# A change to a kernel

A Trainium2 kernel in raw Bass. Each change is traced through the code before it is run; then its result is given, and at the end why.

## The inputs

The reference program's inputs, by name, type and shape:

~~~text
x: float32 [4096, 128]
adj: float32 [4096, 4096]
L0_gnn_weight: float32 [128, 128]
L0_gnn_bias: float32 [128]
L1_gnn_W: float32 [128, 128]
L1_gnn_b: float32 [128]
L2_gnn_W_in: float32 [128, 128]
L2_gnn_W_out: float32 [128, 128]
L3_gnn_W1: float32 [128, 128]
L3_gnn_b1: float32 [128]
L3_gnn_W2: float32 [128, 128]
L3_gnn_b2: float32 [128]
~~~

## The kernel

This version passes the check below. Parts that the changes do not touch are left out, as marked.

~~~python
from contextlib import ExitStack
import numpy as np
import concourse.bass as bass
from concourse import mybir
from concourse.alu_op_type import AluOpType as ALU
F32 = mybir.dt.float32
F32R = mybir.dt.float32r
U32 = mybir.dt.uint32
ACT = mybir.ActivationFunctionType
AX_X = mybir.AxisListType.X
P = 128
N = 4096
NK = N // P
HALF = N // 2
HK = NK // 2
BANK = 512
GROUP = 4
NG = NK // GROUP
BODY = 8
PEELED = 16
LOOPS = (NK - PEELED) // BODY
EARLY = 12
AHEAD_HI, AHEAD_LO = 4, 2
RAW, HI, LO = 4, 4, 2
KEPT = (4, 9)
QUARTER = HK // 4
TOPK = 4
MIN_NORM = 1e-15
MAX_NORM = float(np.float32(1.0) - np.float32(0.004))
CLIP = float(np.float32(1.0 - 1e-7))
ARTANH_MAX_NORM = float(np.arctanh(MAX_NORM))
LN_EPS = 1e-5
DIST_EPS = 1e-10
SWEEPS = [("T", 0, 0, "ball"), ("T", 1, 0, "ball"),
# ... lines 35 to 40 left out
NS = len(SWEEPS)
LAST = NS - 2
SUMMED = (0, 1, 6, 7)
WHOLE = [KEPT] + 11 * [KEPT] + [range(EARLY), (1, 3, 4, 7, 9, 11)]
for _s in range(NS):
    assert all(t < PEELED - RAW for t in WHOLE[_s])
KINDS = ["enter", "none"] + [s[3] for s in SWEEPS]
WEIGHT = {"ball": "ident", "swish": "swish", "swish_norm": "swish", "columns": "out",
          "rows": "in", "embed": "embed", "last": "last"}
YT, NAT, NEAR = ([f"{n}{q}" for q in range(4)] for n in ("yT", "nat", "near"))
NORM_V = ["stats", "diff", "msum", "vsum", "dsq", "var", "vareps", "rstd", "shift"]
ARTANH_V = ["plus", "minus", "inv", "ratio", "sq", "p1", "p2", "p3", "p4", "small", "gap", "pick", "artanh"]
STEPS = {
    "enter": {
        "v": [n + "0" for n in NORM_V] + [n + "1" for n in NORM_V] + ["hT0", "hT1", "hh", "hh_sum", "mb0", "mb_sum0", "mb1", "mb_sum1", "floor", "h_clip"]
        + ["h_" + n for n in ARTANH_V]
        + ["hn_inv", "arg", "arg2", "cap", "mx_inv", "q", "q_sq", "x2", "xy", "xy1", "top", "left", "x2y2",
           "den", "den_floor", "den_inv", "top_q", "a", "c", "ax2", "cxy", "m_half", "m_part", "cc", "m_sum",
           "m_guard", "m_floor", "m_clip"]
        + ["m_" + n for n in ARTANH_V] + ["m_inv2", "m_scale", "a_out", "c_out", "out0", "out1"],
        "a": ["std0", "h0", "std1", "h1", "h_sq0", "mx_sq0", "mx_sq1", "norms", "h_ln", "tanh", "m_norm", "m_ln",
              "cb0", "cb1"],
        "p": ["hT0", "hT1", "mx0", "mx1"]},
    "none": {"v": [], "a": [], "p": []},
    "ball": {
        "v": ["s_sum", "s_floor", "s_inv", "s_scale", "u_norm", "u_floor", "u_inv", "u_scale", "scale", "res"]
        + NORM_V,
        "a": YT + ["s_sq", "relu", "relu_sq", "norms", "u_tanh", "std", "out"], "p": NAT},
    "swish": {"v": ["biased"], "a": YT + ["out"], "p": NAT},
    "swish_norm": {"v": ["biased", "res"] + NORM_V, "a": YT + ["swish", "std", "out"], "p": NAT},
    "columns": {"v": ["sum", "pos", "masked", "one", "safe", "inv", "res"], "a": YT, "p": NAT},
    "rows": {"v": ["sum", "pos", "masked", "one", "safe", "inv", "dinv", "res"] + NORM_V
# ... lines 73 to 77 left out
PSUM_READ = {"ball": ("a", "relu_sq"), "swish": ("v", "biased"),
             "swish_norm": ("v", "biased"), "columns": ("v", "res"), "rows": ("v", "res"),
             "embed": ("v", "z3"), "last": ("v", "out3")}
OPERAND = {"ball": ("a", "out"), "swish": ("a", "out"),
           "swish_norm": ("a", "out"), "rows": ("a", "out")}
OPERAND_OF = {2: 0, 4: 2, 6: 4, 8: 4, 10: 8}
WHEN = {
# ... lines 85 to 94 left out
NEAR_AT = {}
# ... lines 96 to 101 left out
GV = ["neg", "eps", "sum", "total", "dlast", "scale", "operand", "places"]
GA = ["dist", "weight", "root"]
ZP = ["zT0", "zT1", "sq0", "sq1"]
ZA = ["hi0", "sq0", "hi1", "sq1", "row0", "row1"]
ZV = ["lo0", "lo1", "row0", "row1", "neg", "zero"]
def step_counts():
    at = {}
    for who in "vap":
        n = 0
        for e, kind in enumerate(KINDS):
            at[who, e, "begin"] = n
            for name in STEPS[kind][who]:
                n += 1
                at[who, e, name] = n
            at[who, e, "end"] = n
    return at
def graph_layers(nc, x, adj, adj_t, w_ball_t, b_ball, w_swish, b_swish, w_in, w_out, w_embed, b_embed,
# ... lines 119 to 121 left out
    for s, (mat, _, _, _) in enumerate(SWEEPS):
# ... lines 123 to 138 left out
    with ExitStack() as ctx:
        def sb(name, shape, dt=F32):
            return ctx.enter_context(nc.sbuf_tensor(name, shape, dt))
        def sem(name):
            return ctx.enter_context(nc.semaphore(name))
# ... lines 144 to 147 left out
        operand = [sb("operand0", [P, NK, P]), sb("operand1", [P, NK, P])]
        res = sb("res", [P, NK, P])
        work = sb("work", [P, 2, HALF])
        yT, scr = work[:, 0, :], work[:, 1, :]
        split_x = sb("split_x", [P, 2, GROUP, 2, P], F32R)
        weights = {n: sb("weight_" + n, [P, P]) for n in ("ident", "ball", "swish", "in", "out", "embed", "last")}
        bias = {n: sb("bias_" + n, [P, P]) for n in ("ball", "swish", "embed", "last")}
        ball_bias = sb("ball_bias", [P, P])
        bb = sb("bb", [P, 8])
        stats = sb("stats", [P, NK, 6])
        SMALL = 40
# ... lines 159 to 180 left out
        rows = operand[1]
        near_rows = operand[1][:, 0:HK, :].rearrange("p (r t) f -> p r t f", t=TOPK)
        near_sum = operand[1][:, HK:NK, :]
        ps = ctx.enter_context(nc.psum_tensor("ps", [P, 8, BANK], F32))
        def by_tile(ap):
            return ap.rearrange("p (k f) -> p k f", f=P)
        def flat(ap):
            return ap.rearrange("p k f -> p (k f)")
        def acc(half):
            return flat(ps[:, 4 * half:4 * half + 4, :])
        def nat(half):
            return by_tile(acc(half))
        BANKS = [slice(q * BANK, (q + 1) * BANK) for q in range(4)]
        def half_of(buf, half):
            return buf[:, half * HK:(half + 1) * HK]
        def per_node(v):
            return v.unsqueeze(2).broadcast_to([P, HK, P])
        def per_feature(v):
            return v[:, :].unsqueeze(1).broadcast_to([P, HK, P])
        def sink(i):
            return hi[:, i, :]
        def flat2(buf):
            return buf[:, :, :].rearrange("p a n -> p (a n)")
# ... lines 204 to 206 left out
        const_in = sem("const_in")
        CONSTS = 11
# ... lines 209 to 213 left out
        setup_v, setup_a, setup_g = sem("setup_v"), sem("setup_a"), sem("setup_g")
# ... lines 215 to 228 left out
        def wait(eng, who, e, name):
            if at[who, e, name] > 0:
                eng.wait_ge(step[who], at[who, e, name])
        class Steps:
            def __init__(self, eng, who):
                self.eng, self.who, self.count = eng, who, 0
            def did(self, e, name, ins):
                assert at[self.who, e, name] == self.count + 1, (KINDS[e], name)
                self.count += 1
                ins.then_inc(step[self.who], 1)
            def own(self):
                self.eng.wait_ge(step[self.who], self.count)
        class Woven:
            def __init__(self, steps):
                self.steps, self.behind = steps, 0
                if steps is not None:
                    self.behind = next(steps, None)
            def after(self, t):
                while self.behind is not None and self.steps is not None and self.behind <= t:
                    self.behind = next(self.steps, None)
            def finish(self):
                self.after(NK)
        def apart(eng):
            eng.sem_inc(waited)
        def wait_operand(eng, s, half):
            if s >= LAST:
                eng.wait_ge(gv, len(GV) * NG)
                return
            if s < 2:
                wait(eng, "v", 0, f"out{half}")
                return
            e = OPERAND_OF[s - s % 2] + half + 2
            who, name = OPERAND[KINDS[e]]
            wait(eng, who, e, name)
        def wait_tile(eng, s, t, i=0):
            if (s, t) not in ring_no:
                eng.wait_ge(kept_in[SWEEPS[s][1]][KEPT.index(t)], 16)
            else:
                r = ring_no[s, t]
                eng.wait_ge(raw_in[r % RAW], 16 * (r // RAW + 1) + 16 * (BODY // RAW) * i)
        def loaded(s, t):
            if (s, t) not in ring_no:
                return kept_tiles[:, SWEEPS[s][1], KEPT.index(t), :]
            return raw[:, ring_no[s, t] % RAW, :]
        def slot_free(eng, s, t, i, no, tiles, depth):
            if no >= depth:
                before = tiles[no - depth] if t < PEELED else NK * s + t - depth
                eng.wait_ge(tile_done, before + 1 + BODY * i)
# ... lines 277 to 287 left out
            def store_rows(g, i=0):
                sp.wait_ge(gv, len(GV) * g + GV.index("operand") + 1 + 2 * len(GV) * i)
                apart(sp)
                if g >= 2:
                    sp.wait_ge(rows_out[g % 2], 16 * (g // 2) + 16 * i)
                apart(sp)
                k = bass.ds(GROUP * g + 2 * GROUP * i, GROUP)
                sp.dma_start(rows_view[:, k, :], operand[0][:, k, :]).then_inc(rows_out[g % 2], 16)
            for s, (mat, half, _, _) in enumerate(SWEEPS):
                src = {"T": adj_t, "A": adj}[mat]
                def load(t, i=0):
                    r = ring_no[s, t]
                    if r >= RAW:
                        before = tile_at[r - RAW] if t < PEELED else NK * s + t - RAW
                        s_, t_ = before // NK, before % NK
                        if t_ in WHOLE[s_]:
                            sp.wait_ge(tile_done, before + 1)
                        else:
                            sp.wait_ge(lo_ready, lo_no[s_, t_] + 1 + BODY * i)
                    sp.dma_start(raw[:, r % RAW, :],
                                 src[bass.ds((t + BODY * i) * P, P), half * HALF:(half + 1) * HALF]
                                 ).then_inc(raw_in[r % RAW], 16)
                if s == LAST:
                    def load_next(j, i):
                        sp.wait_ge(tile_done, NK * s + j + 1 + RAW * i)
                        r = ring_no[s, j]
                        sp.dma_start(raw[:, r % RAW, :],
                                     src[bass.ds((RAW + j + RAW * i) * P, P), half * HALF:(half + 1) * HALF]
                                     ).then_inc(raw_in[r % RAW], 16)
# ... lines 317 to 350 left out
        def _(act):
            steps = Steps(act, "a")
            did = steps.did
            def v(i):
                return sm[:, i, 0:HK]
            def w(i):
                return sm[:, i, :]
            def begin(e):
                for who in "vp":
                    wait(act, who, e, "begin")
                if e > 0:
                    steps.own()
            def normalise(e, dst, name, when):
                yield next(when)
                wait(act, "v", e, "vareps")
                did(e, "std", nc.scalar.activation(v(6), v(5), ACT.Sqrt))
                for k in range(HK):
                    if k % QUARTER == 0:
                        yield next(when)
                    if k == 0:
                        wait(act, "v", e, "shift_d" if KINDS[e] == "rows" else "shift")
                    ins = nc.scalar.activation(dst[:, k, :], res[:, e % 2 * HK + k, :], ACT.Relu,
                                               scale=sm[:, 7, k:k + 1], bias=sm[:, 8, k:k + 1])
                did(e, name, ins)
            def square_sums(e, name, dst, src, sums, when=None, ready=None):
                for k in range(HK):
                    if when is not None and k % QUARTER == 0:
                        yield next(when)
                    if ready is not None and k % QUARTER == 0:
                        ready(k // QUARTER)
                    ins = nc.scalar.activation(dst[:, k, :], src[:, k, :], ACT.Square, accum_out=sums[:, k:k + 1])
                did(e, name, ins)
                steps.own()
            def epilogue(e):
# ... lines 385 to 419 left out
                elif kind == "embed":
                    yield from square_sums(e, "z_sq", by_tile(yT), half_of(z, half), half_of(z_sq, half), when,
                                           lambda q: wait(act, "v", e, f"leaky{q}"))
                if kind in ("ball", "swish_norm", "rows"):
                    dst = operand[0 if kind == "rows" else 1]
                    yield from normalise(e, half_of(dst, half), "out", when)
            def hi_part(s, t, i=0):
                mat, half, _, _ = SWEEPS[s]
                n, tile = hi_no[s, t], loaded(s, t)
                wait_tile(act, s, t, i)
                slot_free(act, s, t, i, n, hi_tile, HI)
                if s in SUMMED:
                    sums = {"T": col_part, "A": row_part}[mat]
                    nc.scalar.activation(hi[:, n % HI, :], tile, ACT.Identity,
                                         accum_out=sums[:, half, bass.ds(t + BODY * i, 1)]).then_inc(hi_ready, 1)
                else:
                    nc.scalar.copy(hi[:, n % HI, :], tile).then_inc(hi_ready, 1)
            def enter():
                for h in range(2):
                    wait(act, "v", 0, f"vareps{h}")
                    did(0, f"std{h}", nc.scalar.activation(half_of(w(6), h), half_of(w(5), h), ACT.Sqrt))
                    wait(act, "v", 0, f"shift{h}")
                    for k in range(h * HK, (h + 1) * HK):
                        ins = nc.scalar.activation(rows[:, k, :], res[:, k, :], ACT.Relu,
                                                   scale=sm[:, 7, k:k + 1], bias=sm[:, 8, k:k + 1])
                    did(0, f"h{h}", ins)
                steps.own()
                for _ in square_sums(0, "h_sq0", by_tile(sink(0)), half_of(rows, 0), w(9)[:, 0:HK]):
                    pass
                for h in range(2):
                    wait(act, "p", 0, f"mx{h}")
                    for _ in square_sums(0, f"mx_sq{h}", by_tile(sink(1 + h)), nat(h), half_of(w(10), h)):
                        pass
                wait(act, "v", 0, "hh_sum")
                did(0, "norms", nc.scalar.activation(sm[:, 11:13, :], sm[:, 9:11, :], ACT.Sqrt))
                wait(act, "v", 0, "h_ratio")
                did(0, "h_ln", nc.scalar.activation(w(19), w(18), ACT.Ln))
                wait(act, "v", 0, "arg2")
                did(0, "tanh", nc.scalar.activation(w(27), w(26), ACT.Tanh))
                hi_part(0, 0)
                hi_part(0, 1)
                wait(act, "v", 0, "m_guard")
                did(0, "m_norm", nc.scalar.activation(w(11), w(9), ACT.Sqrt))
                wait(act, "v", 0, "m_ratio")
                did(0, "m_ln", nc.scalar.activation(w(19), w(18), ACT.Ln))
                wait(act, "v", 0, "c_out")
                for h in range(2):
                    for k in range(h * HK, (h + 1) * HK):
                        ins = nc.scalar.activation(by_tile(flat2(work))[:, k, :], ball_bias[:], ACT.Copy,
                                                   scale=sm[:, 32, k:k + 1])
                    did(0, f"cb{h}", ins)
                hi_part(0, 2)
                hi_part(0, 3)
            act.wait_ge(const_in, 16 * CONSTS)
            nc.scalar.activation(ball_bias[:], bias["ball"][:], ACT.Square, accum_out=bb[:, 0:1]).then_inc(setup_a, 1)
            act.wait_ge(setup_a, 1)
            nc.scalar.activation(bb[:, 1:2], bb[:, 0:1], ACT.Sqrt).then_inc(setup_a, 1)
            act.wait_ge(setup_v, 1)
            nc.scalar.activation(bb[:, 3:4], bb[:, 2:3], ACT.Tanh).then_inc(setup_a, 1)
            act.wait_ge(setup_v, 4)
            nc.scalar.activation(scr[:, 0:P], ball_bias[:], ACT.Square, accum_out=bb[:, 6:7]).then_inc(setup_a, 1)
            act.wait_ge(setup_a, 4)
            enter()
            def scale_near(k, i=0):
                r = k % GROUP
                act.wait_ge(fetched[r], 16 * TOPK * (k // GROUP + 1) + 16 * TOPK * i)
                apart(act)
                for t in range(TOPK):
                    ins = nc.scalar.activation(near_rows[:, r, t, :], near_rows[:, r, t, :], ACT.Copy,
                                               scale=near_w[:, bass.ds(k + GROUP * i, 1), t])
                ins.then_inc(near_scaled, 1)
            for s, (mat, half, src, kind) in enumerate(SWEEPS):
                if s == LAST:
                    def make_zT(h):
                        act.wait_ge(zp, ZP.index(f"zT{h}") + 1)
                        if h == 0:
                            act.wait_ge(tile_done, NK * s)
                        nc.scalar.copy(zT[:, 0, h * HALF:(h + 1) * HALF], acc(h)).then_inc(za, 1)
                        nc.scalar.activation(raw[:, h, :], acc(h), ACT.Square).then_inc(za, 1)
                    tail = epilogue(s + 1)
                    next(tail)
# ... lines 501 to 505 left out
                    for h in range(2):
                        act.wait_ge(zp, ZP.index(f"sq{h}") + 1)
                        nc.scalar.copy(sq_row[:, h * HALF:(h + 1) * HALF], acc(h)).then_inc(za, 1)
                    def weigh(g, i):
                        act.wait_ge(gv, len(GV) * g + GV.index("eps") + 1 + 2 * len(GV) * i)
                        nc.scalar.activation(gd[:, g % 2, :, :], gd[:, g % 2, :, :], ACT.Sqrt).then_inc(ga, 1)
                        act.wait_ge(ga, len(GA) * g + 1 + 2 * len(GA) * i)
                        k = bass.ds(GROUP * g + 2 * GROUP * i, GROUP)
                        nc.scalar.activation(near_w[:, k, :], gd[:, g % 2, :, :], ACT.Exp, scale=-0.5).then_inc(ga, 1)
                    def root(g, i):
                        act.wait_ge(gv, len(GV) * g + GV.index("total") + 1 + 2 * len(GV) * i)
                        nc.scalar.activation(gs[:, g % 2, 1, :], gs[:, g % 2, 0, :], ACT.Sqrt).then_inc(ga, 1)
                    def leave(g, i=0):
                        for r in range(GROUP):
# ... lines 520 to 542 left out
                def split_group(g, i=0):
                    if GROUP * g < PEELED:
                        wait_operand(act, s, g // (NG // 2))
                    n = sx_no[s, g]
                    if n >= 2:
                        before = sx_end[n - 2] if GROUP * g < PEELED else NK * s + GROUP * (g - 1)
                        act.wait_ge(tile_done, before + BODY * i)
                    nc.scalar.copy(split_x[:, n % 2, :, 0, :], operand[src][:, bass.ds(GROUP * g + BODY * i, GROUP), :]
                                   ).then_inc(sx_hi, 1)
# ... lines 552 to 576 left out
        def _(dve):
            steps = Steps(dve, "v")
            def v(i):
                return sm[:, i, 0:HK]
            def w(i):
                return sm[:, i, :]
            def did(e, name, ins):
                steps.did(e, name, ins)
                steps.own()
            def row_sum(dst, src):
                return nc.vector.tensor_reduce(dst, src, AX_X, ALU.add)
            def begin(e):
                for who in "ap":
                    wait(dve, who, e, "begin")
            def norm_stats(e, tiles, v, when, part=""):
                for i, k in enumerate(tiles):
                    if i % QUARTER == 0:
                        yield next(when, None)
                    ins = nc.vector.bn_stats(stats[:, i, :], res[:, k, :])
                st = stats[:, 0:len(tiles), :]
                did(e, "stats" + part, ins)
                did(e, "diff" + part, nc.vector.tensor_tensor(v(0), st[:, :, 1], st[:, :, 4], ALU.subtract))
                did(e, "msum" + part, nc.vector.tensor_tensor(v(1), st[:, :, 1], st[:, :, 4], ALU.add))
                did(e, "vsum" + part, nc.vector.tensor_tensor(v(2), st[:, :, 2], st[:, :, 5], ALU.add))
                did(e, "dsq" + part, nc.vector.tensor_tensor(v(3), v(0), v(0), ALU.mult))
                did(e, "var" + part, nc.vector.scalar_tensor_tensor(v(4), v(3), P / 4.0, v(2), ALU.mult, ALU.add))
                did(e, "vareps" + part, nc.vector.tensor_scalar(v(5), v(4), 1.0 / P, LN_EPS, ALU.mult, ALU.add))
                yield next(when, None)
                wait(dve, "a", e, "std" + part)
                did(e, "rstd" + part, nc.vector.reciprocal(v(7), v(6)))
                did(e, "shift" + part, nc.vector.scalar_tensor_tensor(v(8), v(1), -0.5, v(7), ALU.mult, ALU.mult))
                if KINDS[e] == "rows":
                    half = e % 2
                    did(e, "rstd_d" + part, nc.vector.tensor_tensor(v(7), v(7), half_of(dinv, half), ALU.mult))
                    did(e, "shift_d" + part, nc.vector.tensor_tensor(v(8), v(8), half_of(dinv, half), ALU.mult))
# ... lines 612 to 623 left out
                did(e, pre + "gap", nc.vector.scalar_tensor_tensor(w(23), w(19), -0.5, w(21), ALU.mult, ALU.add))
                did(e, pre + "pick", nc.vector.tensor_tensor(w(23), w(23), w(22), ALU.mult))
                did(e, pre + "artanh", nc.vector.scalar_tensor_tensor(dst, w(19), 0.5, w(23), ALU.mult, ALU.add))
            def lo_part(s, t, i=0):
                n, n_hi = lo_no[s, t], hi_no[s, t]
                dve.wait_ge(hi_ready, n_hi + 1 + BODY * i)
                slot_free(dve, s, t, i, n, lo_tile, LO)
                nc.vector.tensor_tensor(lo[:, n % LO, :], loaded(s, t), hi[:, n_hi % HI, :].bitcast(F32), ALU.subtract
                                        ).then_inc(lo_ready, 1)
            def enter():
                for h in range(2):
                    dve.wait_ge(x_in[h], 16)
                    for _ in norm_stats(0, range(h * HK, (h + 1) * HK), lambda i: half_of(w(i), h), iter(()), str(h)):
                        pass
                for h in range(2):
                    wait(dve, "p", 0, f"hT{h}")
                    did(0, f"hT{h}", nc.vector.tensor_copy(work[:, h, :], acc(h)))
                pad = [flat(half_of(operand[0], h)) for h in range(2)]
                did(0, "hh", nc.vector.tensor_tensor(by_tile(pad[1]), half_of(rows, 1), half_of(rows, 1), ALU.mult))
                did(0, "hh_sum", row_sum(half_of(w(9), 1), by_tile(pad[1])))
                for h in range(2):
                    wait(dve, "a", 0, f"mx_sq{h}")
                    did(0, f"mb{h}", nc.vector.tensor_tensor(by_tile(pad[h]), nat(h), per_feature(ball_bias), ALU.mult))
                    did(0, f"mb_sum{h}", row_sum(half_of(w(13), h), by_tile(pad[h])))
                wait(dve, "a", 0, "norms")
                did(0, "floor", nc.vector.tensor_scalar(sm[:, 11:13, :], sm[:, 11:13, :], MIN_NORM, None, ALU.max))
                did(0, "h_clip", nc.vector.tensor_scalar(w(14), w(11), CLIP, None, ALU.min))
                artanh_h = w(24)
                artanh(0, "h_", w(14), artanh_h)
                did(0, "hn_inv", nc.vector.reciprocal(w(25), w(11)))
                did(0, "arg", nc.vector.tensor_tensor(w(25), w(25), w(12), ALU.mult))
                did(0, "arg2", nc.vector.tensor_tensor(w(26), w(25), artanh_h, ALU.mult))
                wait(dve, "a", 0, "tanh")
                did(0, "cap", nc.vector.tensor_scalar(w(27), w(27), MAX_NORM, None, ALU.min))
                did(0, "mx_inv", nc.vector.reciprocal(w(28), w(12)))
# ... lines 659 to 679 left out
                lo_part(0, 0)
                wait(dve, "a", 0, "m_norm")
                did(0, "m_floor", nc.vector.tensor_scalar(w(11), w(11), MIN_NORM, None, ALU.max))
                did(0, "m_clip", nc.vector.tensor_scalar(w(14), w(11), MAX_NORM, None, ALU.min))
# ... lines 684 to 696 left out
            def add_rows(half, src, scale, when, ready=None, done=None):
                for k in range(HK):
                    if k % QUARTER == 0:
                        yield next(when)
                    if ready is not None and k % QUARTER == 0:
                        ready(k // QUARTER)
                    ins = nc.vector.scalar_tensor_tensor(res[:, half * HK + k, :], src[:, k, :], scale[:, k:k + 1],
                                                         res[:, half * HK + k, :], ALU.mult, ALU.add)
                    if done is not None and k % QUARTER == QUARTER - 1:
                        done(k // QUARTER, ins)
                return ins
            def inverse_sums(e, parts, total):
                did(e, "sum", nc.vector.tensor_tensor(total[:], parts[:, 0, :], parts[:, 1, :], ALU.add))
                did(e, "pos", nc.vector.tensor_scalar(pos[:], total[:], 0.0, None, ALU.is_gt))
                did(e, "masked", nc.vector.tensor_tensor(inv_sum[:], total[:], pos[:], ALU.mult))
                did(e, "one", nc.vector.tensor_scalar(one[:], pos[:], -1.0, 1.0, ALU.mult, ALU.add))
                did(e, "safe", nc.vector.tensor_tensor(inv_sum[:], inv_sum[:], one[:], ALU.add))
                did(e, "inv", nc.vector.reciprocal(inv_sum[:], inv_sum[:]))
            def epilogue(e):
# ... lines 716 to 721 left out
                if kind == "ball":
                    wait(dve, "a", e, "s_sq")
                    did(e, "s_sum", row_sum(v(9), by_tile(scr)))
                    yield next(when)
                    wait(dve, "a", e, "norms")
                    did(e, "s_floor", nc.vector.tensor_scalar(v(13), v(11), MIN_NORM, None, ALU.max))
                    did(e, "s_inv", nc.vector.reciprocal(v(14), v(13)))
# ... lines 729 to 757 left out
                elif kind == "embed":
                    for k in range(HK):
                        q = k // QUARTER
                        if k % QUARTER == 0:
                            if q > 0:
                                yield next(when)
                            wait(dve, "p", e, f"nat{q}")
                        n_ = half * HK + k
                        ins = nc.vector.scalar_tensor_tensor(by_tile(scr)[:, k, :], nat(half)[:, k, :], dinv[:, n_:n_ + 1],
# ... lines 767 to 771 left out
                                z[:, n_ + 1 - QUARTER:n_ + 1, :], part, 0.1, part, ALU.mult, ALU.max))
                elif kind == "last":
                    did(e, "biased", nc.vector.tensor_tensor(half_of(res, half), half_of(res, half),
                                                             per_feature(bias["last"]), ALU.add))
                    yield from add_rows(half, nat(half), half_of(dlast, half), when,
                                        lambda q: wait(dve, "p", e, f"nat{q}"),
                                        lambda q, ins: did(e, f"out{q}", ins))
                if kind in ("ball", "swish_norm", "rows"):
                    yield from norm_stats(e, range(half * HK, (half + 1) * HK), v, when)
            dve.wait_ge(setup_a, 2)
            nc.vector.tensor_scalar(bb[:, 2:3], bb[:, 1:2], MIN_NORM, None, ALU.max).then_inc(setup_v, 1)
            dve.wait_ge(setup_v, 1)
            nc.vector.reciprocal(bb[:, 4:5], bb[:, 2:3]).then_inc(setup_v, 1)
            dve.wait_ge(setup_v, 2)
            dve.wait_ge(setup_a, 3)
            nc.vector.scalar_tensor_tensor(bb[:, 5:6], bb[:, 3:4], MAX_NORM, bb[:, 4:5], ALU.min, ALU.mult).then_inc(setup_v, 1)
            dve.wait_ge(setup_v, 3)
            nc.vector.tensor_scalar(ball_bias[:], bias["ball"][:], bb[:, 5:6], None, ALU.mult).then_inc(setup_v, 1)
            dve.wait_ge(setup_v, 4)
            dve.wait_ge(setup_a, 4)
            enter()
            def sum_near(k, i=0):
                if k == HK:
                    wait(dve, "p", NS, "near3")
                near = near_rows[:, k % GROUP, :, :]
                dve.wait_ge(near_scaled, k + 1 + GROUP * i)
                nc.vector.tensor_tensor(near[:, 0:2, :], near[:, 0:2, :], near[:, 2:4, :], ALU.add).then_inc(near_done, 1)
                dve.wait_ge(near_done, 2 * k + 1 + 2 * GROUP * i)
                nc.vector.tensor_tensor(near_sum[:, bass.ds(k % HK + GROUP * i, 1), :], near[:, 0:1, :], near[:, 1:2, :],
                                        ALU.add).then_inc(near_done, 1)
            for s, (mat, half, src, kind) in enumerate(SWEEPS):
                if s == LAST:
# ... lines 804 to 810 left out
                    for h in range(2):
                        dve.wait_ge(za, ZA.index(f"row{h}") + 1)
                        row = sq_row[32:64, h * HALF:(h + 1) * HALF]
                        nc.vector.tensor_tensor(row, acc(h)[32:64, :], row.bitcast(F32), ALU.subtract).then_inc(zv, 1)
                    wait(dve, "a", s + 1, "z_sq")
                    nc.vector.tensor_scalar(neg_sq[:], z_sq[:], -1.0, None, ALU.mult).then_inc(zv, 1)
                    dve.wait_ge(zv, ZV.index("row1") + 1)
                    nc.vector.memset(acc(0), 0.0).then_inc(zv, 1)
                    def settle_a(g, i):
                        b, base = g % 2, len(GV) * g + 2 * len(GV) * i
                        dve.wait_ge(ranked, 2 * GROUP * (g + 1) + 4 * GROUP * i)
                        nc.vector.tensor_scalar(gd[:, b, :, :], top[:, b, :, 0:TOPK], 0.0, -1.0, ALU.min, ALU.mult).then_inc(gv, 1)
                        dve.wait_ge(gv, base + 1)
                        nc.vector.tensor_scalar(gd[:, b, :, :], gd[:, b, :, :], DIST_EPS, None, ALU.add).then_inc(gv, 1)
                    def settle_b(g, i):
                        b, base = g % 2, len(GV) * g + 2 * len(GV) * i
                        k = bass.ds(GROUP * g + 2 * GROUP * i, GROUP)
                        dve.wait_ge(ga, len(GA) * g + GA.index("weight") + 1 + 2 * len(GA) * i)
                        row_sum(gs[:, b, 0, :], near_w[:, k, :]).then_inc(gv, 1)
                        dve.wait_ge(gv, base + 3)
                        nc.vector.tensor_tensor(gs[:, b, 0, :], gs[:, b, 0, :], deg[:, k], ALU.add).then_inc(gv, 1)
                    def settle_c(g, i):
# ... lines 833 to 835 left out
                        dve.wait_ge(ga, len(GA) * g + GA.index("root") + 1 + 2 * len(GA) * i)
                        nc.vector.reciprocal(dlast[:, k], gs[:, b, 1, :]).then_inc(gv, 1)
                        dve.wait_ge(gv, base + 5)
                        nc.vector.tensor_tensor(gs[:, b, 2, :], dlast[:, k], droot[:, k], ALU.mult).then_inc(gv, 1)
# ... lines 840 to 845 left out
                    def rank(g, i=0):
                        for r in range(GROUP):
# ... lines 848 to 851 left out
                            apart(dve)
                            nc.vector.max(top[:, g % 2, r, :], dist[k % 2][:, :]).then_inc(ranked, 1)
                            dve.wait_ge(ranked, 2 * k + 1 + 4 * GROUP * i)
                            apart(dve)
# ... lines 856 to 869 left out
                def split_group(g, i=0):
                    n = sx_no[s, g]
                    dve.wait_ge(sx_hi, n + 1 + (BODY // GROUP) * i)
                    nc.vector.tensor_tensor(split_x[:, n % 2, :, 1, :], operand[src][:, bass.ds(GROUP * g + BODY * i, GROUP), :],
                                            split_x[:, n % 2, :, 0, :].bitcast(F32), ALU.subtract).then_inc(sx_lo, 1)
# ... lines 875 to 896 left out
        def _(pool):
# ... lines 898 to 902 left out
            def stage(g, i=0):
                if g >= 2:
                    pool.wait_ge(zz_done, 4 * GROUP * (g - 1) + 8 * GROUP * i)
                cols = bass.ds(GROUP * P * g + 2 * GROUP * P * i, GROUP * P)
                for part in range(2):
                    ins = nc.gpsimd.tensor_copy(split_x[:, g % 2, :, part, :], by_tile(zT[:, part, cols].bitcast(F32)))
                ins.then_inc(z_staged, 1)
            def stage_x(i):
                pool.wait_ge(gv, len(GV) + len(GV) * i)
                pool.wait_ge(tile_done, NK * LAST + RAW * i)
                nc.gpsimd.tensor_copy(early_x[:], operand[0][:, bass.ds(RAW * i, RAW), :]).then_inc(x_staged, 1)
            pool.wait_ge(setup_g, 4)
            pool.wait_ge(zv, 2)
# ... lines 916 to 933 left out
        def _(pe):
            steps = Steps(pe, "p")
            def epilogue(e):
# ... lines 937 to 941 left out
                if kind == "last":
                    pe.wait_ge(near_done, 2 * HK * (half + 1))
                    for k in range(HK):
                        ins = nc.tensor.matmul(nat(half)[:, k, :], near_sum[:, k, :], weights["ident"][:],
# ... lines 946 to 949 left out
                for k in range(HK):
                    if k % QUARTER == 0:
                        wait(pe, "a", e, f"yT{k // QUARTER}")
                    ins = nc.tensor.matmul(nat(half)[:, k, :], by_tile(yT)[:, k, :], weights[WEIGHT[kind]][:],
                                           start=True, stop=True, skip_group_check=True)
                    if k % QUARTER == QUARTER - 1:
                        steps.did(e, f"nat{k // QUARTER}", ins)
            pe.wait_ge(const_in, 16 * CONSTS)
            for h in range(2):
                wait(pe, "a", 0, f"h{h}")
                for k in range(HK):
                    ins = nc.tensor.transpose(nat(h)[:, k, :], rows[:, h * HK + k, :], weights["ident"][:])
                steps.did(0, f"hT{h}", ins)
            for h in range(2):
                wait(pe, "v", 0, f"hT{h}")
                for k in range(HK):
                    ins = nc.tensor.matmul(nat(h)[:, k, :], by_tile(work[:, h, :])[:, k, :], weights["ball"][:],
                                           start=True, stop=True)
                steps.did(0, f"mx{h}", ins)
            for s, (mat, half, src, kind) in enumerate(SWEEPS):
                if s == LAST:
                    for h in range(2):
                        if h == 1:
                            for _ in epilogue(s + 1):
                                pass
                        for k in range(HK):
                            if h == 0 and k == 0:
                                wait(pe, "v", s, "leaky3")
                            if h == 1 and k % QUARTER == 0:
                                wait(pe, "v", s + 1, f"leaky{k // QUARTER}")
                            ins = nc.tensor.transpose(nat(h)[:, k, :], z[:, h * HK + k, :], weights["ident"][:])
                        ins.then_inc(zp, 1)
                    pe.wait_ge(setup_g, 4)
                    for h in range(2):
                        pe.wait_ge(za, ZA.index(f"sq{h}") + 1)
                        pe.wait_ge(zv, h + 1)
                        for b in range(4):
                            ins = nc.tensor.matmul(ps[:, 4 * h + b, :], pick_half[:], raw[:, h, b * BANK:(b + 1) * BANK],
                                                   start=True, stop=True)
                        ins.then_inc(zp, 1)
                    pe.wait_ge(zv, ZV.index("row1") + 1)
                    pe.wait_ge(za, len(ZA))
                    def early(j, i):
                        r = ring_no[s, j]
                        pe.wait_ge(x_staged, 1 + i)
                        pe.wait_ge(raw_in[r % RAW], 16 * (r // RAW + 1) + 16 * i)
                        for b in range(4):
                            ins = nc.tensor.matmul(ps[:, b, :], early_x[:, j, :], raw[:, r % RAW, b * BANK:(b + 1) * BANK],
                                                   start=False, stop=True, skip_group_check=True)
                        ins.then_inc(tile_done, 1)
                    def distances(g, i=0):
                        pe.wait_ge(z_staged, g + 1 + 2 * i)
                        for r in range(GROUP):
                            k = GROUP * g + r
                            for c in range(4):
                                n = 4 * k + c
                                if n >= 2:
                                    pe.wait_ge(zz_out, n - 1 + 8 * GROUP * i)
                                for b in (2 * c, 2 * c + 1):
                                    cols, bank = slice(b * BANK, (b + 1) * BANK), ps[:, 4 + b % 4, :]
# ... lines 1010 to 1018 left out
                    distances(1)
                    pe.wait_ge(zv, ZV.index("zero") + 1)
                    with pe.Fori(0, NG // 2 - 1) as i:
                        distances(2, i)
                        distances(3, i)
                if s < 2:
                    wait(pe, "v", 0, f"out{s}")
                elif s > LAST:
                    pe.wait_ge(zz_out, 4 * NK)
                elif s < LAST:
                    who, name = PSUM_READ[KINDS[s]]
                    wait(pe, who, s, name)
                def products(t, i=0):
                    if t in WHOLE[s]:
                        wait_operand(pe, s, t // HK)
                        wait_tile(pe, s, t)
                        if s in SUMMED:
                            pe.wait_ge(hi_ready, hi_no[s, t] + 1)
                        parts = ((operand[src][:, t, :], loaded(s, t)),)
                    else:
                        n = sx_no[s, t // GROUP]
                        pe.wait_ge(sx_lo, n + 1 + (BODY // GROUP) * i)
                        pe.wait_ge(hi_ready, hi_no[s, t] + 1 + BODY * i)
                        pe.wait_ge(lo_ready, lo_no[s, t] + 1 + BODY * i)
# ... lines 1043 to 1060 left out
def kernel(x, adj, L0_gnn_weight, L0_gnn_bias, L1_gnn_W, L1_gnn_b, L2_gnn_W_in, L2_gnn_W_out,
# ... lines 1062 to 1071 left out
    args = [nc.dram_tensor(n, a.shape, F32, kind="ExternalInput").ap() for n, a in arrays.items()]
    rows_dram = nc.dram_tensor("rows", (N, P), F32, kind="Internal").ap()
    out = nc.dram_tensor("out", (N, P), F32, kind="ExternalOutput").ap()
# ... lines 1075 to 1078 left out
~~~

## The check

Each version is built for the chip and then run in the instruction-level simulator with its race detector on. The run must end, and the outputs must be finite and agree with the reference within bounds. A version can fail by a data race, a semaphore race, a deadlock, NaN or inf, wrong values, a read of memory that it has not written, or a refusal by the build. The simulator fills memory that was never written with NaN and refuses most reads of bytes that still belong to an earlier tile. The race detector takes semaphore waits and drains, with what follows from them, as order. Queue order serves between TensorE's matmuls and transposes, except in the row-tile case below; on another engine it does not order a compute instruction's write after an earlier compute instruction's read, whatever the distance. It also counts as data races, when nothing orders them, two engines on one PSUM bank and 32-partition quadrant, reads included; two matmuls from different row tiles of one tiling mode into one bank and quadrant; and two Pool instructions in which different Q7 cores both read or both write the same 16 partitions, the cores being counted from each operand's start partition. A wait on an engine's compute instruction covers its earlier compute instructions. Most reads of SBUF or PSUM bytes last written under another tensor's name are refused, padding included.

## Change 1, to the kernel above

~~~diff
--- before.py
+++ after.py
@@ -1,4 +1,5 @@
 from contextlib import ExitStack
+from itertools import repeat
 import numpy as np
 import concourse.bass as bass
 from concourse import mybir
@@ -52,15 +53,16 @@
 ARTANH_V = ["plus", "minus", "inv", "ratio", "sq", "p1", "p2", "p3", "p4", "small", "gap", "pick", "artanh"]
 STEPS = {
     "enter": {
-        "v": [n + "0" for n in NORM_V] + [n + "1" for n in NORM_V] + ["hT0", "hT1", "hh", "hh_sum", "mb0", "mb_sum0", "mb1", "mb_sum1", "floor", "h_clip"]
+        "v": [n + "0" for n in NORM_V] + [n + "1" for n in NORM_V]
+        + [f"{n}{h}" for h in range(2) for n in ("hT_0", "hT_1", "hT_2", "hT_3", "hh", "hh_sum")] + ["mb0", "mb_sum0", "mb1", "mb_sum1", "floor", "h_clip"]
         + ["h_" + n for n in ARTANH_V]
         + ["hn_inv", "arg", "arg2", "cap", "mx_inv", "q", "q_sq", "x2", "xy", "xy1", "top", "left", "x2y2",
            "den", "den_floor", "den_inv", "top_q", "a", "c", "ax2", "cxy", "m_half", "m_part", "cc", "m_sum",
            "m_guard", "m_floor", "m_clip"]
         + ["m_" + n for n in ARTANH_V] + ["m_inv2", "m_scale", "a_out", "c_out", "out0", "out1"],
-        "a": ["std0", "h0", "std1", "h1", "h_sq0", "mx_sq0", "mx_sq1", "norms", "h_ln", "tanh", "m_norm", "m_ln",
+        "a": ["std0", "h_00", "h_10", "h_20", "h_30", "std1", "h_01", "h_11", "h_21", "h_31", "mx_sq0", "mx_sq1", "norms", "h_ln", "tanh", "m_norm", "m_ln",
               "cb0", "cb1"],
-        "p": ["hT0", "hT1", "mx0", "mx1"]},
+        "p": [f"{n}_{q}{h}" for h in range(2) for n in ("hT", "mx") for q in range(4)]},
     "none": {"v": [], "a": [], "p": []},
     "ball": {
         "v": ["s_sum", "s_floor", "s_inv", "s_scale", "u_norm", "u_floor", "u_inv", "u_scale", "scale", "res"]
@@ -434,6 +436,16 @@
                                          accum_out=sums[:, half, bass.ds(t + BODY * i, 1)]).then_inc(hi_ready, 1)
                 else:
                     nc.scalar.copy(hi[:, n % HI, :], tile).then_inc(hi_ready, 1)
+            def bias_point():
+                act.wait_ge(const_in, 16 * CONSTS)
+                nc.scalar.activation(ball_bias[:], bias["ball"][:], ACT.Square, accum_out=bb[:, 0:1]).then_inc(setup_a, 1)
+                act.wait_ge(setup_a, 1)
+                nc.scalar.activation(bb[:, 1:2], bb[:, 0:1], ACT.Sqrt).then_inc(setup_a, 1)
+                act.wait_ge(setup_v, 1)
+                nc.scalar.activation(bb[:, 3:4], bb[:, 2:3], ACT.Tanh).then_inc(setup_a, 1)
+                act.wait_ge(setup_v, 4)
+                nc.scalar.activation(scr[:, 0:P], ball_bias[:], ACT.Square, accum_out=bb[:, 6:7]).then_inc(setup_a, 1)
+                act.wait_ge(setup_a, 4)
             def enter():
                 for h in range(2):
                     wait(act, "v", 0, f"vareps{h}")
@@ -442,15 +454,15 @@
                     for k in range(h * HK, (h + 1) * HK):
                         ins = nc.scalar.activation(rows[:, k, :], res[:, k, :], ACT.Relu,
                                                    scale=sm[:, 7, k:k + 1], bias=sm[:, 8, k:k + 1])
-                    did(0, f"h{h}", ins)
+                        if k % QUARTER == QUARTER - 1:
+                            did(0, f"h_{k % HK // QUARTER}{h}", ins)
+                bias_point()
                 steps.own()
-                for _ in square_sums(0, "h_sq0", by_tile(sink(0)), half_of(rows, 0), w(9)[:, 0:HK]):
-                    pass
                 for h in range(2):
-                    wait(act, "p", 0, f"mx{h}")
-                    for _ in square_sums(0, f"mx_sq{h}", by_tile(sink(1 + h)), nat(h), half_of(w(10), h)):
+                    for _ in square_sums(0, f"mx_sq{h}", by_tile(sink(h)), nat(h), half_of(w(10), h), repeat(0),
+                                         lambda q: wait(act, "p", 0, f"mx_{q}{h}")):
                         pass
-                wait(act, "v", 0, "hh_sum")
+                wait(act, "v", 0, "hh_sum1")
                 did(0, "norms", nc.scalar.activation(sm[:, 11:13, :], sm[:, 9:11, :], ACT.Sqrt))
                 wait(act, "v", 0, "h_ratio")
                 did(0, "h_ln", nc.scalar.activation(w(19), w(18), ACT.Ln))
@@ -470,15 +482,6 @@
                     did(0, f"cb{h}", ins)
                 hi_part(0, 2)
                 hi_part(0, 3)
-            act.wait_ge(const_in, 16 * CONSTS)
-            nc.scalar.activation(ball_bias[:], bias["ball"][:], ACT.Square, accum_out=bb[:, 0:1]).then_inc(setup_a, 1)
-            act.wait_ge(setup_a, 1)
-            nc.scalar.activation(bb[:, 1:2], bb[:, 0:1], ACT.Sqrt).then_inc(setup_a, 1)
-            act.wait_ge(setup_v, 1)
-            nc.scalar.activation(bb[:, 3:4], bb[:, 2:3], ACT.Tanh).then_inc(setup_a, 1)
-            act.wait_ge(setup_v, 4)
-            nc.scalar.activation(scr[:, 0:P], ball_bias[:], ACT.Square, accum_out=bb[:, 6:7]).then_inc(setup_a, 1)
-            act.wait_ge(setup_a, 4)
             enter()
             def scale_near(k, i=0):
                 r = k % GROUP
@@ -630,17 +633,31 @@
                 slot_free(dve, s, t, i, n, lo_tile, LO)
                 nc.vector.tensor_tensor(lo[:, n % LO, :], loaded(s, t), hi[:, n_hi % HI, :].bitcast(F32), ALU.subtract
                                         ).then_inc(lo_ready, 1)
+            def bias_point():
+                dve.wait_ge(setup_a, 2)
+                nc.vector.tensor_scalar(bb[:, 2:3], bb[:, 1:2], MIN_NORM, None, ALU.max).then_inc(setup_v, 1)
+                dve.wait_ge(setup_v, 1)
+                nc.vector.reciprocal(bb[:, 4:5], bb[:, 2:3]).then_inc(setup_v, 1)
+                dve.wait_ge(setup_v, 2)
+                dve.wait_ge(setup_a, 3)
+                nc.vector.scalar_tensor_tensor(bb[:, 5:6], bb[:, 3:4], MAX_NORM, bb[:, 4:5], ALU.min, ALU.mult).then_inc(setup_v, 1)
+                dve.wait_ge(setup_v, 3)
+                nc.vector.tensor_scalar(ball_bias[:], bias["ball"][:], bb[:, 5:6], None, ALU.mult).then_inc(setup_v, 1)
+                dve.wait_ge(setup_v, 4)
+                dve.wait_ge(setup_a, 4)
             def enter():
                 for h in range(2):
                     dve.wait_ge(x_in[h], 16)
                     for _ in norm_stats(0, range(h * HK, (h + 1) * HK), lambda i: half_of(w(i), h), iter(()), str(h)):
                         pass
+                bias_point()
+                pad = [flat(half_of(operand[0], h)) for h in range(2)]
                 for h in range(2):
-                    wait(dve, "p", 0, f"hT{h}")
-                    did(0, f"hT{h}", nc.vector.tensor_copy(work[:, h, :], acc(h)))
-                pad = [flat(half_of(operand[0], h)) for h in range(2)]
-                did(0, "hh", nc.vector.tensor_tensor(by_tile(pad[1]), half_of(rows, 1), half_of(rows, 1), ALU.mult))
-                did(0, "hh_sum", row_sum(half_of(w(9), 1), by_tile(pad[1])))
+                    for q, cols in enumerate(BANKS):
+                        wait(dve, "p", 0, f"hT_{q}{h}")
+                        did(0, f"hT_{q}{h}", nc.vector.tensor_copy(work[:, h, cols], acc(h)[:, cols]))
+                    did(0, f"hh{h}", nc.vector.tensor_tensor(by_tile(pad[h]), half_of(rows, h), half_of(rows, h), ALU.mult))
+                    did(0, f"hh_sum{h}", row_sum(half_of(w(9), h), by_tile(pad[h])))
                 for h in range(2):
                     wait(dve, "a", 0, f"mx_sq{h}")
                     did(0, f"mb{h}", nc.vector.tensor_tensor(by_tile(pad[h]), nat(h), per_feature(ball_bias), ALU.mult))
@@ -778,17 +795,6 @@
                                         lambda q, ins: did(e, f"out{q}", ins))
                 if kind in ("ball", "swish_norm", "rows"):
                     yield from norm_stats(e, range(half * HK, (half + 1) * HK), v, when)
-            dve.wait_ge(setup_a, 2)
-            nc.vector.tensor_scalar(bb[:, 2:3], bb[:, 1:2], MIN_NORM, None, ALU.max).then_inc(setup_v, 1)
-            dve.wait_ge(setup_v, 1)
-            nc.vector.reciprocal(bb[:, 4:5], bb[:, 2:3]).then_inc(setup_v, 1)
-            dve.wait_ge(setup_v, 2)
-            dve.wait_ge(setup_a, 3)
-            nc.vector.scalar_tensor_tensor(bb[:, 5:6], bb[:, 3:4], MAX_NORM, bb[:, 4:5], ALU.min, ALU.mult).then_inc(setup_v, 1)
-            dve.wait_ge(setup_v, 3)
-            nc.vector.tensor_scalar(ball_bias[:], bias["ball"][:], bb[:, 5:6], None, ALU.mult).then_inc(setup_v, 1)
-            dve.wait_ge(setup_v, 4)
-            dve.wait_ge(setup_a, 4)
             enter()
             def sum_near(k, i=0):
                 if k == HK:
@@ -956,16 +962,17 @@
                         steps.did(e, f"nat{k // QUARTER}", ins)
             pe.wait_ge(const_in, 16 * CONSTS)
             for h in range(2):
-                wait(pe, "a", 0, f"h{h}")
-                for k in range(HK):
-                    ins = nc.tensor.transpose(nat(h)[:, k, :], rows[:, h * HK + k, :], weights["ident"][:])
-                steps.did(0, f"hT{h}", ins)
-            for h in range(2):
-                wait(pe, "v", 0, f"hT{h}")
-                for k in range(HK):
-                    ins = nc.tensor.matmul(nat(h)[:, k, :], by_tile(work[:, h, :])[:, k, :], weights["ball"][:],
-                                           start=True, stop=True)
-                steps.did(0, f"mx{h}", ins)
+                for q in range(4):
+                    wait(pe, "a", 0, f"h_{q}{h}")
+                    for k in range(q * QUARTER, (q + 1) * QUARTER):
+                        ins = nc.tensor.transpose(nat(h)[:, k, :], rows[:, h * HK + k, :], weights["ident"][:])
+                    steps.did(0, f"hT_{q}{h}", ins)
+                for q in range(4):
+                    wait(pe, "v", 0, f"hT_{q}{h}")
+                    for k in range(q * QUARTER, (q + 1) * QUARTER):
+                        ins = nc.tensor.matmul(nat(h)[:, k, :], by_tile(work[:, h, :])[:, k, :], weights["ball"][:],
+                                               start=True, stop=True)
+                    steps.did(0, f"mx_{q}{h}", ins)
             for s, (mat, half, src, kind) in enumerate(SWEEPS):
                 if s == LAST:
                     for h in range(2):
~~~

### Trace

1. Hunks in the diff's order.
   - Import of `repeat`.
   - `STEPS["enter"]`: the "v", "a" and "p" lists get per-quarter names, `hh`/`hh_sum` become per half, and `h_sq0` goes.
   - ACT: the bias setup becomes `bias_point()`, called after the `h` loop. It touches `ball_bias`, `bb`, `scr[:, 0:P]`, `setup_a`.
   - ACT `enter`: increments per quarter of `rows`, no `h_sq0`, sinks 0 and 1 instead of 1 and 2, `mx_sq` waits per quarter, `norms` waits on `hh_sum1`.
   - DVE: its `bias_point()` runs after both `norm_stats`. PSUM copies go by bank into `work`, with `hh`/`hh_sum` for both halves through `pad[h]` in `operand[0]`.
   - PE: transposes and products by quarter, half 0 complete before half 1.

2. Do the lists match the order of `did`, which asserts it? QUARTER = 4, HK = 16.
   - ACT, h=0: `std0`, then k=3, 7, 11, 15 give `h_00, h_10, h_20, h_30`. For h=1, k=19 gives 19 % 16 // 4 = 0, so `h_01`, and k=31 gives `h_31`. Then come `mx_sq0`, `mx_sq1`, `norms`. This equals the list.
   - DVE: the comprehension yields `hT_00, hT_10, hT_20, hT_30, hh0, hh_sum0`, then the same with 1, then `mb0`. The code does the same.
   - PE: `hT_00..hT_30, mx_00..mx_30`, then half 1, as in its loop.
   No assertion fires. Parts of `enter` and other users of `at` are left out; every printed user of an old name has been renamed.

3. Does the moved setup form a wait cycle?
   - DVE `norm_stats` part 0 needs `x_in[0]`, reaches `vareps0`, and waits for `std0`. ACT issues `std0` straight after `vareps0`, with no setup before it. After `shift0`, ACT does `h_00..h_30`. Half 1 goes the same way.
   - DVE enters `bias_point` after `shift1`; ACT enters after `h_31`, which needs only `shift1`.
   - ACT increments `setup_a` to 1 and, after its own wait, to 2. DVE takes 2, sets `setup_v` 1, then 2. ACT takes `setup_v` 1 and gives `setup_a` 3. DVE takes 3, gives `setup_v` 3 and 4. ACT takes 4 and gives `setup_a` 4. Both leave.
   - PE waits `const_in`, transposes half 0 on `h_q0`, then waits `hT_00`, which DVE issues after its setup. `mx_00..mx_30` follow, then half 1's transposes on `h_q1`, already done. DVE waits for `hT_01` only after `hT_30`, `hh0` and `hh_sum0`, while PE needs just `hT_30` to get there.
   - ACT `mx_sq0` waits `mx_00` first; nothing ahead of that on PE or DVE waits for `mx_sq0`. `norms` waits `hh_sum1`, which precedes DVE's own wait on `mx_sq0`.
   The printed chain has no cycle.

4. Does anything that used to follow the setup now run without its cover? The early ACT work reads `res` and `sm`. `res` is covered by DVE's `x_in[h]` wait, carried through `vareps{h}`; `sm` rows 7 and 8 are covered by `shift{h}`. Neither reads a constant tensor. PE has its own `const_in` wait for `weights`. DVE first reads `bias["ball"]` after `setup_a` 2, which follows ACT's `const_in` wait. `mb{h}` reads the `ball_bias` that DVE wrote itself, under its `setup_v` 4 wait.

5. `scr[:, 0:P]` is `work[:, 1, 0:128]`. Could the setup's dump collide with the copy `hT_01`, which writes `work[:, 1, 0:512]`? ACT's write is the increment that brings `setup_a` to 4, and DVE executes `dve.wait_ge(setup_a, 4)` before any copy. The write therefore lands first, and the copy replaces it before PE reads.

6. PSUM banks. `nat(h)[:, k, :]` with k = 4q..4q+3 is 512 fp32, exactly bank 4h+q.
   - First trip: PE fills bank 0 (`hT_00`); DVE copies bank 0 to `work[:, 0, 0:512]`; PE overwrites bank 0 only after `wait(pe, "v", 0, "hT_00")`. Meanwhile DVE reads bank 1.
   - Middle: PE transposes half 1 into banks 4 to 7 while ACT squares banks 0 to 3, bank q after `mx_q0`. DVE copies bank 4 after `hT_01`.
   - Last: `mx_31` writes bank 7 after DVE's `hT_31`; ACT reads bank 7 after `mx_31`.
   - Can DVE and ACT both read one bank? `mb0` reads banks 0 to 3 after `mx_sq0` is complete, while ACT moves on to banks 4 to 7; `mb1` waits `mx_sq1`.
   The Trainium skill's PSUM page counts read against read on one bank and quadrant as a collision, and no pair here meets. Each product has `start=True`, which by the same page clears bits and not data, so the neighbours in the bank keep their values.

7. The operand of the products: k in quarter q reads `work` columns 512q to 512q+511, the columns that `hT_qh` covers. `acc(h)[:, cols]` and `work[:, h, cols]` are both [128, 512] fp32, legal for DVE from PSUM to SBUF.

8. `hh{h}` reads `rows` half h, written by ACT. DVE has no direct ACT wait there. It has waited for PE `hT_3h`, and PE had waited `h_3h`, which covers the earlier ACT activations; the order follows transitively. The output `by_tile(pad[h])` has [128, 16, 128] shape. `mb{h}` rewrites `pad[h]` after `hh_sum{h}`, and DVE's `did` calls `own()` each time, closing both RAW and WAR.

9. `w(9)` must be full before `norms` reads `sm[:, 9:11, :]`. `hh_sum0` writes columns 0 to 15 and `hh_sum1` columns 16 to 31; `wait(act, "v", 0, "hh_sum1")` covers both. `w(10)` comes from ACT's accumulators, with `own()` at the end of each `square_sums`. No waiter for `h_sq0` is printed.

10. Sinks: `mx_sq0` dumps into `hi[:, 0]`, `mx_sq1` into `hi[:, 1]`, and `hi_part(0, 0)` and `hi_part(0, 1)` later write the same slots on ACT. Queue order would not suffice as cover, but `square_sums` ends with `steps.own()` after each, so the dumps are complete. `repeat(0)` feeds `next(when)` without end, and the loop `for _ in ...: pass` drains the generator; the lambda runs within its own h.

11. Weighing. Names, counts, banks and the setup handshake all close on printed lines, and the sums compute the same values on another engine. The riskiest new access is PE overwriting a bank while DVE still copies the half; it is closed by `wait(pe, "v", 0, f"hT_{q}{h}")` with bank-exact quarters. Next is the `scr` dump, closed by `setup_a` 4. A pass is expected, the remaining doubt lying in left-out lines.

Verdict before the run: it passes the check (chance of passing: 91 in 100).

### Result

The version passed the check.

## Why change 1 passed

A near version deadlocked:

~~~text
DeadlockException: Deadlock detected!
simulate(): machine quiescent with 45 timeline(s) still parked — deadlock:
  core 0 I-2181: parked on SemWait { wait: SyncWait { sync_type: semaphore, id: 119, ant_name: Some("setup_v"), wait_mode: sem_ge_imm, wait_value: Some(1), wait_reg: None }, receive_overhead_ns: 8 }
  core 0 I-5456: parked on SemWait { wait: SyncWait { sync_type: semaphore, id: 117, ant_name: Some("a_step"), wait_mode: sem_ge_imm, wait_value: Some(6), wait_reg: None }, receive_overhead_ns: 7 }
[cut]
~~~

From that version to this one:

~~~diff
--- before.py
+++ after.py
@@ -457,6 +457,5 @@
                         if k % QUARTER == QUARTER - 1:
                             did(0, f"h_{k % HK // QUARTER}{h}", ins)
-                    if h == 0:
-                        bias_point()
+                bias_point()
                 steps.own()
                 for h in range(2):
~~~

The easiest place to break is where ACT's `bias_point()` sits. It waits `act.wait_ge(setup_v, 1)`, which only DVE's `bias_point()` can raise, and DVE calls that only after `norm_stats` for both halves. In `norm_stats` for half 1, DVE waits for `std1`, so ACT must issue `std1` before it blocks on `setup_v`. Here it does: `bias_point()` stands after the `h` loop, past `std1` and `h_31`.

The near version called it under `if h == 0:`, inside that loop. ACT then stopped after `h_30` with `std1` unissued. By the "a" list, `std0` is 1, `h_00` to `h_30` are 2 to 5 and `std1` is 6. That fits the message: I-2181 parked on `setup_v` at 1, likely ACT, and I-5456 parked on `a_step` at 6, likely DVE. Each holds what the other needs. The message is cut, so the other parked timelines are not shown.

The deciding rule comes from the code: in a two-way handshake, the first wait on the partner must stand on each engine after everything the partner needs before its own part. Elsewhere the change holds by bank: PE overwrites bank 4h+q only after `wait(pe, "v", 0, f"hT_{q}{h}")`, and the setup dump into `scr` lands before `dve.wait_ge(setup_a, 4)` passes.

On a chip. No chip run of this version is shown, and a pass in the simulator leaves that open.

The trace in hindsight. The forecast was right. Step 3 decided it: ACT enters the setup after `h_31`, DVE after `shift1`, and the handshake then runs `setup_a` 1 and 2, `setup_v` 1 and 2, `setup_a` 3, `setup_v` 3 and 4, `setup_a` 4, without a cycle. The near version's run supports that, since moving only that call deadlocks. Step 11 ranked the PE overwrite of a bank as riskiest, while the near run broke the handshake, which step 3 had already closed. Step 10's claim that `hi_part(0, 0)` and `hi_part(0, 1)` use slots 0 and 1 rests on the left-out `hi_no`. The result settles for the simulator the doubts about left-out lines of `enter`.

To carry over. When a setup exchange between two in-order engines is moved into a longer sequence, check on each engine that everything the partner waits for before its own part is issued before the exchange's first wait.
